# A change to a kernel

A Trainium2 kernel in raw Bass. Each change is traced through the code before it is run; then its result is given, and at the end why.

## The inputs

From the reference program:

~~~python
kernel_name = 'mk_xattn_ffn_d1_seqx_r4_00b82a'
~~~

The reference program's inputs, by name, type and shape:

~~~text
x: float32 [8, 100, 512]
ctx_2048: float32 [8, 361, 512]
L0_xattn_Wq: float32 [512, 512]
L0_xattn_Wk: float32 [512, 512]
L0_xattn_Wv: float32 [512, 512]
L0_ffn_gate_w: float32 [16, 512]
L0_ffn_w_gate: float32 [16, 352, 512]
L0_ffn_w_up: float32 [16, 352, 512]
L0_ffn_w_down: float32 [16, 512, 352]
~~~

## The kernel

This version passes the check below. Parts that the changes do not touch are left out, as marked.

~~~python
from contextlib import ExitStack
import concourse.bass as bass
from concourse import mybir
F32 = mybir.dt.float32
F32R = mybir.dt.float32r
F16 = mybir.dt.float16
ALU = mybir.AluOpType
ACT = mybir.ActivationFunctionType
AX = mybir.AxisListType
P = 128
LN_EPS = 1e-5
RMS_EPS = 1e-6
TOP_K = 6
def xattn_moe_program(nc, x, ctx_t, w_kvq, gate_t, w_moe, eye, out_t):
    B, N, D = x.shape
    _, _, KT, M = ctx_t.shape
    E = gate_t.shape[2]
    TILES = w_moe.shape[0]
    FE = TILES * P // E
    H = 32
    HD = D // H
    HV = HD + 1
    T = B * N
    NH = T // 2
    MT = [(0, P), (P, P), (2 * P, M - 2 * P)]
    PAIRS = H // 2
    HG = 4
    GH = H // HG
    UNITS = HG * len(MT)
    KQ = 4
    TR = 9
    PER = 11
    EPER = PER * P // FE
    ITER = TILES // PER
    assert PER * P == EPER * FE and ITER * PER == TILES and D == KT * P and T == 2 * NH
    GROUPS = [(0, 4), (4, 8), (8, 11)]
    HSLOT = [0, 1, 2, 3, 4, 5, 6, 7, 1, 2, 3]
    WR = 4
    CASES = [(0, 0), (0, 1), (1, 0)]
    scratch = nc.dram_tensor("combine_scratch", (E, T), F32, kind="Internal").ap()
    with ExitStack() as ctx:
        def sem(name):
            return ctx.enter_context(nc.semaphore(name))
        def tensors(stack):
            return (lambda name, shape, dt=F32: stack.enter_context(nc.sbuf_tensor(name, shape, dt)),
                    lambda name, shape, dt=F32: stack.enter_context(nc.psum_tensor(name, shape, dt)))
        staging = ExitStack()
        sb, _ = tensors(staging)
        w_raw = sb("w_raw", [P, 3, KT, D])
        staging.close()
        sb, _ = tensors(ctx)
        y_sum = sb("y_sum", [P, KT, T])
        h_parts = [sb("h_hi", [P, KT, T], F32R), sb("h_lo", [P, KT, T], F32R)]
        id32 = sb("id32", [P, P])
        id16 = sb("id16", [P, P], F16)
        gate_w = sb("gate_w", [P, KT, E])
        cw = sb("cw", [N, E])
        cw_t = sb("cw_t", [E, T])
        minus_half = sb("minus_half", [P, H])
        rms_eps = sb("rms_eps", [P, H])
        ln_eps = sb("ln_eps", [P, 1])
        carrier = sb("carrier", [1, 1])
        att = ExitStack()
        sb, ps = tensors(att)
        w_parts = [sb("w_hi", [P, 3, KT, D], F32R), sb("w_lo", [P, 3, KT, D], F32R)]
        c_raw = sb("c_raw", [P, KT, M])
        c_parts = [sb("c_hi", [P, KT, M], F32R), sb("c_lo", [P, KT, M], F32R)]
        xin = sb("xin", [N, D])
        xres = sb("xres", [N, D])
        xn = sb("xn", [N, D])
        xt = sb("xt", [P, KT, N])
        x_parts = [sb("xt_hi", [P, KT, N], F32R), sb("xt_lo", [P, KT, N], F32R)]
        stats_x, mv_x, rstd_xb = sb("stats_x", [N, 6]), sb("mv_x", [N, 2]), sb("rstd_xb", [N, 2])
        stats_h, mv_h, rstd_hb = sb("stats_h", [N, 6]), sb("mv_h", [N, 2]), sb("rstd_hb", [N, 2])
        sq = sb("sq", [P, D])
        ss = sb("ss", [P, 2, H])
        ms = sb("ms", [P, H])
        rinv = sb("rinv", [P, 2, H])
        kn = sb("kn", [P, D])
        stack4 = [sb(f"stack4_{i}", [P, H, 4, HD], F16) for i in range(2)]
        k_t = [sb(f"k_t{i}", [P, PAIRS, M], F16) for i in range(2)]
        q_blk = [sb(f"q_blk{i}", [P, PAIRS, 2 * N], F16) for i in range(2)]
        v_ext = [sb(f"v_ext{i}", [P, 3, H, HV]) for i in range(2)]
        probs = [sb(f"probs{i}", [P, GH * N]) for i in range(2)]
        o_inv = sb("o_inv", [N, 2, GH])
        x1 = [sb(f"x1_{i}", [N, D]) for i in range(2)]
        hn = sb("hn", [N, D])
        ht = sb("ht", [P, KT, N])
        lg = sb("lg", [N, E])
# ... lines 90 to 102 left out
        sb, ps = tensors(ctx)
# ... lines 104 to 113 left out
        y_bank = ps("y_bank", [P, 4, 512])
        eye_in, gate_in = sem("eye_in"), sem("gate_in")
        w_in = [sem(f"w_in{i}") for i in range(3)]
        ctx_in, x_in, xres_in = sem("ctx_in"), sem("x_in"), sem("xres_in")
        consts = sem("consts")
        id16_made = sem("id16_made")
        w_hi_made, w_lo_made = sem("w_hi_made"), sem("w_lo_made")
        c_hi_made, c_lo_made = sem("c_hi_made"), sem("c_lo_made")
        bn_x, var_x, rstd_x, xn_made = sem("bn_x"), sem("var_x"), sem("rstd_x"), sem("xn_made")
        xt_made, x_hi_made, x_lo_made = sem("xt_made"), sem("x_hi_made"), sem("x_lo_made")
        kq_done, v_done = sem("kq_done"), sem("v_done")
        sq_made, ss_made, ms_made, rinv_made = sem("sq_made"), sem("ss_made"), sem("ms_made"), sem("rinv_made")
        kn_made, p_hi_made, p_lo_made = sem("kn_made"), sem("p_hi_made"), sem("p_lo_made")
        v_copied = sem("v_copied")
        tr_done, tr_used = sem("tr_done"), sem("tr_used")
        scores_done, probs_made, pv_done, o_normed = sem("scores_done"), sem("probs_made"), sem("pv_done"), sem("o_normed")
        o_inv_made, x1_made = sem("o_inv_made"), sem("x1_made")
        bn_h, var_h, rstd_h, hn_made = sem("bn_h"), sem("var_h"), sem("rstd_h"), sem("hn_made")
        ht_done, ht_made, h_hi_made, h_lo_made = sem("ht_done"), sem("ht_made"), sem("h_hi_made"), sem("h_lo_made")
        x1t_done, x1t_made = sem("x1t_done"), sem("x1t_made")
        lg_done, lg_made, negm_made, pexp_made = sem("lg_done"), sem("lg_made"), sem("negm_made"), sem("pexp_made")
        gate_step, cw_made, cwt_done, cwt_made = sem("gate_step"), sem("cw_made"), sem("cwt_done"), sem("cwt_made")
        rest_made = sem("rest_made")
        scratch_written = sem("scratch_written")
        raw_in = [sem(f"raw_in{i}") for i in range(WR)]
        cwb_in = [sem(f"cwb_in{i}") for i in range(EPER)]
        gu_hi_made, gu_lo_made, dn_hi_made, dn_lo_made = sem("gu_hi_made"), sem("gu_lo_made"), sem("dn_hi_made"), sem("dn_lo_made")
        g_done, u_done = sem("g_done"), sem("u_done")
        silu_made, gu_mult, af_made, a_hi_made, a_lo_made = sem("silu_made"), sem("gu_mult"), sem("af_made"), sem("a_hi_made"), sem("a_lo_made")
        y_done, y_added, out_written = sem("y_done"), sem("y_added"), sem("out_written")
        block = ctx.enter_context(nc.Block())
        def wait(eng, semaphore, value):
            if not isinstance(value, int) or value > 0:
                eng.wait_ge(semaphore, value)
        def carry_wait():
            nc.vector.memset(carrier[:, :], 0.0)
        def batches(eng, one):
            one(None, 1, 0, None)
            one(0, 0, 1, None)
            with eng.Fori(0, (B - 2) // 2) as i:
                one(i * 2 + 1, 1, i * 2 + 2, i * 2)
                one(i * 2 + 2, 0, i * 2 + 3, i * 2 + 1)
            one(B - 1, 1, None, B - 2)
        def hidden_tiles(eng, one, group):
            def round_(i, more):
                for p in range(1, PER):
                    one(i, p)
                    if p == 4:
                        group(i, 0)
                    if p == 8:
                        group(i, 1)
                if more:
                    one(i + 1, 0)
                group(i, 2)
# ... lines 168 to 171 left out
        ITEM = [(0, MT[0][1]), (0, MT[1][1]), (2, N), (0, MT[2][1])]
        LAST_TR = [2, 5, 7, 9]
        def parts_free(n, item):
            return TR * n + LAST_TR[item - 2] - (TR if item < 2 else 0)
        def slot_user(p):
            return p - WR if p >= WR else max(q for q in range(PER) if q % WR == p % WR) - PER
        def loads(i, p):
            return i * len([q for q in range(PER) if q % WR == p % WR]) + p // WR + 1
        def cw_segments(p):
            cuts = {0, P} | {e * FE - p * P for e in range(EPER) if 0 < e * FE - p * P < P}
            if 32 in cuts:
                cuts.add(64)
            cuts = sorted(cuts)
            return [(a, b, (p * P + a) // FE) for a, b in zip(cuts, cuts[1:])]
        @block.sync
        def _(sp):
            sp.dma_start(c_raw[:, :, :], ctx_t[0]).then_inc(ctx_in, 16)
            for j in range(3):
                sp.dma_start(w_raw[:, j, :, :], w_kvq[:, j, :, :]).then_inc(w_in[j], 16)
            sp.dma_start(id32[:, :], eye).then_inc(eye_in, 16)
            sp.dma_start(xin[:, :], x[0]).then_inc(x_in, 16)
            sp.dma_start(gate_w[:, :, :], gate_t).then_inc(gate_in, 16)
            with sp.Fori(1, B) as n:
                sp.wait_ge(c_hi_made, n)
                sp.wait_ge(c_lo_made, n)
                sp.dma_start(c_raw[:, :, :], ctx_t[bass.ds(n, 1)].rearrange("o p k m -> (o p) k m")).then_inc(ctx_in, 16)
                sp.wait_ge(xn_made, n)
                sp.dma_start(xin[:, :], x[bass.ds(n, 1)].rearrange("o t d -> (o t) d")).then_inc(x_in, 16)
            sp.wait_ge(kq_done, KQ * B)
            sp.wait_ge(v_done, 3 * B)
            for t in range(WR):
                sp.dma_start(raw[t][:, :], w_moe[t]).then_inc(raw_in[t], 16)
            sp.wait_ge(cwt_made, B)
            sp.dma_start(scratch, cw_t[:, :]).then_inc(scratch_written, 16)
            sp.wait_ge(scratch_written, 16)
            for e in range(EPER):
                sp.dma_start(cw_b[e][:, :], scratch[e].partition_broadcast(P)).then_inc(cwb_in[e], 16)
            def load_round(i, last):
                for q in range(PER - WR if last else PER):
                    p = (q + WR) % PER
                    j = i + (q + WR) // PER
                    user = slot_user(p) + PER * j
                    sp.wait_ge(dn_hi_made, user + 1)
                    sp.wait_ge(dn_lo_made, user + 1)
                    sp.dma_start(raw[p % WR][:, :], w_moe[bass.ds(i * PER + (q + WR), 1)].rearrange("o p n -> (o p) n"))\
                      .then_inc(raw_in[p % WR], 16)
                    for e in range(EPER):
                        last_tile = ((e + 1) * FE - 1) // P
                        if q == min(last_tile + 1, PER - 1) and not last:
                            sp.wait_ge(af_made, (i * PER + last_tile + 1) * 2)
                            sp.dma_start(cw_b[e][:, :], scratch[bass.ds(i * EPER + (EPER + e), 1)]
                                         .rearrange("o t -> (o t)").partition_broadcast(P)).then_inc(cwb_in[e], 16)
            with sp.Fori(0, ITER - 1) as i:
                load_round(i, False)
            load_round(ITER - 1, True)
            for idx in range(2 * KT):
                dt, half = idx // 2, idx % 2
                sp.wait_ge(y_added, 3 * 2 * KT * ITER - 2 * KT + idx + 1)
                sp.dma_start(out_t[dt, :, half * NH:(half + 1) * NH], y_sum[:, dt, half * NH:(half + 1) * NH])\
                  .then_inc(out_written, 16)
            sp.wait_ge(out_written, 16 * 2 * KT)
        @block.gpsimd
        def _(pool):
            pool.dma_start(xres[:, :], x[0]).then_inc(xres_in, 16)
            nc.gpsimd.memset(minus_half[:, :], -0.5).then_inc(consts, 1)
            nc.gpsimd.memset(rms_eps[:, :], RMS_EPS).then_inc(consts, 1)
            nc.gpsimd.memset(ln_eps[:, :], LN_EPS).then_inc(consts, 1)
            for i in range(2):
                nc.gpsimd.memset(q_blk[i][:, :, :], 0.0).then_inc(consts, 1)
                nc.gpsimd.memset(v_ext[i][:, :, :, :], 1.0).then_inc(consts, 1)
            nc.gpsimd.memset(sc_ext[:, E:E + 1], -1.0).then_inc(consts, 1)
            nc.gpsimd.memset(sc_ext[:, E + 1:E + 2], -2.0).then_inc(consts, 1)
            nc.gpsimd.memset(top_s[:, TOP_K:TOP_K + 1], -1.0).then_inc(consts, 1)
            nc.gpsimd.memset(top_s[:, TOP_K + 1:8], -2.0).then_inc(consts, 1)
            pool.wait_ge(consts, 3)
            def norm_scale(n, i):
                rows = ITEM[i][1]
                pool.wait_ge(ss_made, KQ * n + (i + 1))
                nc.gpsimd.tensor_tensor(ms[0:rows, :], ss[0:rows, i % 2, :], rms_eps[0:rows, :], ALU.add).then_inc(ms_made, 1)
                pool.wait_ge(ms_made, KQ * n + (i + 1))
                wait(pool, kn_made, KQ * n + (i - 1))
                nc.gpsimd.tensor_tensor(rinv[0:rows, i % 2, :], ms[0:rows, :], minus_half[0:rows, :],
                                        ALU.pow).then_inc(rinv_made, 1)
            def layer_scale(t, mv, out, var_made, stat_made, scale_made):
                pool.wait_ge(stat_made, (t + 1) * 2)
                nc.gpsimd.tensor_tensor(out[:, 0:1], mv[:, 1:2], ln_eps[0:N, :], ALU.add).then_inc(var_made, 1)
                pool.wait_ge(var_made, t + 1)
                nc.gpsimd.tensor_tensor(out[:, 1:2], out[:, 0:1], minus_half[0:N, 0:1], ALU.pow).then_inc(scale_made, 1)
            def one(b, par, n, c):
                if c is not None:
                    layer_scale(c, mv_h, rstd_hb, var_h, bn_h, rstd_h)
                    pool.wait_ge(x1_made, c + 1)
                    nc.gpsimd.dma_start(xres[:, :], x[bass.ds(c + 1, 1)].rearrange("o t d -> (o t) d")).then_inc(xres_in, 16)
                if n is not None:
                    norm_scale(n, 0)
                    layer_scale(n, mv_x, rstd_xb, var_x, bn_x, rstd_x)
                    for i in (1, 2, 3):
                        norm_scale(n, i)
            batches(pool, one)
            layer_scale(B - 1, mv_h, rstd_hb, var_h, bn_h, rstd_h)
        @block.scalar
        def _(act):
            def split_w(j):
                act.wait_ge(w_in[j], 16)
                nc.scalar.activation(w_parts[0][:, j, :, :], w_raw[:, j, :, :], ACT.Copy).then_inc(w_hi_made, 1)
            def exps(b, j):
                rows = MT[j % 3][1]
                act.wait_ge(scores_done, b * UNITS + (j + 1))
                wait(act, pv_done, b * UNITS + (j - 1))
                nc.scalar.activation(probs[j % 2][0:rows, :].rearrange("p (a t) -> p a t", a=2),
                                     s_bank[0:rows, :, 0:4 * N], ACT.Exp, scale=float(HD) ** -0.5).then_inc(probs_made, 1)
            def squares(n, i):
                rows = ITEM[i][1]
                act.wait_ge(kq_done, KQ * n + (i + 1))
                wait(act, ss_made, KQ * n + i)
                nc.scalar.activation(sq[0:rows, :], kq_bank[0:rows, i % 2, :], ACT.Square,
                                     scale=float(HD) ** -0.5).then_inc(sq_made, 1)
            def part_hi(n, i):
                step, rows = ITEM[i]
                act.wait_ge(kn_made, KQ * n + (i + 1))
                wait(act, tr_done, parts_free(n, i))
                src = kn[0:rows, :].rearrange("p (h d) -> p h d", d=HD).unsqueeze(2).broadcast_to([rows, H, 2, HD])
                dst = stack4[i % 2][0:rows, :, 0:4:2, :] if step else stack4[i % 2][0:rows, :, 0:2, :]
                nc.scalar.activation(dst, src, ACT.Copy).then_inc(p_hi_made, 1)
            def copy_v(n, mt, par):
                rows = MT[mt][1]
                act.wait_ge(v_done, n * 3 + (mt + 1))
                wait(act, pv_done, (n - 1) * UNITS)
                if isinstance(n, int):
                    act.wait_ge(consts, 7)
                nc.scalar.activation(v_ext[par][0:rows, mt, :, 0:HD], v_bank[0:rows, :].rearrange("p (h d) -> p h d", d=HD),
                                     ACT.Copy).then_inc(v_copied, 1)
            def q_block(n, r, par):
                act.wait_ge(tr_done, n * TR + (6 + r))
                wait(act, scores_done, (n - 1) * UNITS)
                src = tr_bank[:, :].rearrange("p (a t) -> p a t", a=8)
                for h in range(2):
                    last = nc.scalar.activation(q_blk[par][64 * h:64 * h + 64, 8 * r:8 * r + 8, h * N:(h + 1) * N],
                                                src[64 * h:64 * h + 64, :, 0:N], ACT.Copy)
                last.then_inc(tr_used, 1)
            def one(b, par, n, c):
                q = 1 - par
                for j in range(UNITS):
                    if b is not None:
                        exps(b, j)
                    if n is not None:
                        if j == 0:
                            if isinstance(n, int) and n == 0:
                                split_w(0)
                            act.wait_ge(ctx_in, (n + 1) * 16)
                            wait(act, kq_done, n * KQ)
                            wait(act, v_done, n * 3)
                            nc.scalar.activation(c_parts[0][:, :, :], c_raw[:, :, :], ACT.Copy).then_inc(c_hi_made, 1)
                            if isinstance(n, int) and n == 0:
                                split_w(1)
                        if j == 1:
                            squares(n, 0)
                        if j == 2:
                            part_hi(n, 0)
                            copy_v(n, 0, q)
                            if isinstance(n, int) and n == 0:
                                split_w(2)
                        if j == 3:
                            squares(n, 1)
                        if j == 4:
                            part_hi(n, 1)
                            copy_v(n, 1, q)
                            act.wait_ge(xt_made, n + 1)
                            wait(act, kq_done, n * KQ - 1)
                            nc.scalar.activation(x_parts[0][:, :, :], xt[:, :, :], ACT.Copy).then_inc(x_hi_made, 1)
                        if j == 5:
                            squares(n, 2)
                        if j == 6:
                            part_hi(n, 2)
                            squares(n, 3)
                        if j == 7:
                            part_hi(n, 3)
                            copy_v(n, 2, q)
                            q_block(n, 0, q)
                        if j == 8:
                            q_block(n, 1, q)
                    if c is not None:
                        tail(c, j)
            def tail(c, j):
                if j == 4:
                    act.wait_ge(ht_made, c + 1)
                    nc.scalar.activation(h_parts[0][:, :, bass.ds(c * N, N)], ht[:, :, :], ACT.Copy).then_inc(h_hi_made, 1)
                if j == 7:
                    act.wait_ge(negm_made, c + 1)
                    nc.scalar.activation(pexp[:, :], lg[:, :], ACT.Exp, bias=neg_m[:, :],
                                         accum_out=pinv[:, 0:1]).then_inc(pexp_made, 1)
            batches(act, one)
            def split_gu(i, p):
                act.wait_ge(raw_in[p % WR], loads(i, p) * 16)
                nc.scalar.activation(gu_parts[p % WR][0][:, :, :, :].rearrange("p a k f -> p (a k f)"),
                                     raw[p % WR][:, 0:2 * D], ACT.Copy).then_inc(gu_hi_made, 1)
            split_gu(0, 0)
            split_gu(0, 1)
            for j in range(UNITS):
                tail(B - 1, j)
            act.wait_ge(cw_made, B)
            def silu(t, half):
                act.wait_ge(g_done, t * 2 + (half + 1))
                wait(act, gu_mult, t * 2 + (half - 1))
                nc.scalar.activation(act_g[half][:, :], g_bank[:, half, 0:NH], ACT.Silu).then_inc(silu_made, 1)
            def tile(i, p):
                t = i * PER + p
                if p + 2 < PER or not isinstance(i, int) or i < ITER - 1:
                    split_gu(i + (p + 2) // PER, (p + 2) % PER)
                for half in range(2):
                    silu(t, half)
                    act.wait_ge(af_made, t * 2 + (half + 1))
                    nc.scalar.activation(a_parts[HSLOT[p]][0][:, half * NH:(half + 1) * NH], act_f[half][:, :],
                                         ACT.Copy).then_inc(a_hi_made, 1)
                nc.scalar.activation(dn_parts[HSLOT[p]][0][:, :], raw[p % WR][:, 2 * D:3 * D], ACT.Copy).then_inc(dn_hi_made, 1)
            hidden_tiles(act, tile, lambda i, g: None)
        @block.vector
        def _(dve):
            def split_w(j):
                dve.wait_ge(w_hi_made, j + 1)
                nc.vector.tensor_tensor(w_parts[1][:, j, :, :], w_raw[:, j, :, :], w_parts[0][:, j, :, :].bitcast(F32),
                                        ALU.subtract).then_inc(w_lo_made, 1)
            def sums(n, i):
                rows = ITEM[i][1]
                dve.wait_ge(sq_made, KQ * n + (i + 1))
                wait(dve, ms_made, KQ * n + (i - 1))
                nc.vector.tensor_reduce(ss[0:rows, i % 2, :], sq[0:rows, :].rearrange("p (h d) -> p h d", d=HD),
                                        AX.X, ALU.add).then_inc(ss_made, 1)
            def normed(n, i):
                step, rows = ITEM[i]
                dve.wait_ge(rinv_made, KQ * n + (i + 1))
                wait(dve, p_hi_made, KQ * n + i)
                scale = rinv[0:rows, i % 2, :].unsqueeze(2).broadcast_to([rows, H, HD])
                nc.vector.tensor_tensor(kn[0:rows, :].rearrange("p (h d) -> p h d", d=HD),
                                        kq_bank[0:rows, i % 2, :].rearrange("p (h d) -> p h d", d=HD),
                                        scale, ALU.mult).then_inc(kn_made, 1)
                dve.wait_ge(p_hi_made, KQ * n + (i + 1))
                src = kn[0:rows, :].rearrange("p (h d) -> p h d", d=HD).unsqueeze(2).broadcast_to([rows, H, 2, HD])
                hi = stack4[i % 2][0:rows, :, 0:4:2, :] if step else stack4[i % 2][0:rows, :, 0:2, :]
                lo = stack4[i % 2][0:rows, :, 1:4:2, :] if step else stack4[i % 2][0:rows, :, 2:4, :]
                nc.vector.tensor_tensor(lo, src, hi, ALU.subtract).then_inc(p_lo_made, 1)
            def k_block(n, mt, r, par, which):
                r0, rows = MT[mt]
                dve.wait_ge(tr_done, n * TR + which)
                wait(dve, scores_done, (n - 1) * UNITS)
                nc.vector.tensor_copy(k_t[par][:, 8 * r:8 * r + 8, r0:r0 + rows],
                                      tr_bank[:, :].rearrange("p (a t) -> p a t", a=8)[:, :, 0:rows]).then_inc(tr_used, 1)
            def o_norm(b, g, par):
                dve.wait_ge(pv_done, b * UNITS + 3 * (g + 1))
                acc = o_bank[0:N, g % 2, 0:GH * HV].rearrange("p (h v) -> p h v", v=HV)
                wait(dve, o_normed, b * HG + (g - 1))
                nc.vector.reciprocal(o_inv[:, g % 2, :].unsqueeze(2), acc[:, :, HD:HV]).then_inc(o_inv_made, 1)
                dve.wait_ge(o_inv_made, b * HG + (g + 1))
                nc.vector.tensor_tensor(x1[par][:, g * GH * HD:(g + 1) * GH * HD].rearrange("p (h d) -> p h d", d=HD),
                                        acc[:, :, 0:HD], o_inv[:, g % 2, :].unsqueeze(2).broadcast_to([N, GH, HD]),
                                        ALU.mult).then_inc(o_normed, 1)
            def layer_stats(t, src, stats, mv, made):
                nc.vector.bn_stats(stats[:, :], src).then_inc(made, 1)
                dve.wait_ge(made, t * 2 + 1)
                carry_wait()
                nc.vector.bn_aggr(mv[:, :], stats[:, :]).then_inc(made, 1)
            def one(b, par, n, c):
                q = 1 - par
                for j in range(UNITS):
                    if c is not None and j < 3:
                        tail(c, j, q)
                    if b is not None and j in (4, 7, 10):
                        o_norm(b, j // 3 - 1, par)
                    if n is not None:
                        prepare(n, j, q)
                    if c is not None and j >= 3:
                        tail(c, j, q)
            def prepare(n, j, q):
                if j == 0:
                    if isinstance(n, int) and n == 0:
                        split_w(0)
                    dve.wait_ge(c_hi_made, n + 1)
                    nc.vector.tensor_tensor(c_parts[1][:, :, :], c_raw[:, :, :], c_parts[0][:, :, :].bitcast(F32),
                                            ALU.subtract).then_inc(c_lo_made, 1)
                    if isinstance(n, int) and n == 0:
                        split_w(1)
                if j == 1:
                    sums(n, 0)
                    dve.wait_ge(x_in, (n + 1) * 16)
                    layer_stats(n, xin[:, :], stats_x, mv_x, bn_x)
                if j == 2:
                    normed(n, 0)
                    dve.wait_ge(rstd_x, n + 1)
                    wait(dve, tr_done, (n - 1) * TR + 3)
                    nc.vector.tensor_scalar(xn[:, :], xin[:, :], mv_x[:, 0:1], rstd_xb[:, 1:2],
                                            ALU.subtract, ALU.mult).then_inc(xn_made, 1)
                    if isinstance(n, int) and n == 0:
                        split_w(2)
                        dve.wait_ge(eye_in, 16)
                        nc.vector.tensor_copy(id16[:, :], id32[:, :]).then_inc(id16_made, 1)
                if j == 3:
                    k_block(n, 0, 0, q, 1)
                    sums(n, 1)
                if j == 4:
                    normed(n, 1)
                    k_block(n, 0, 1, q, 2)
                    dve.wait_ge(tr_done, n * TR + 3)
                    wait(dve, x_hi_made, n)
                    nc.vector.tensor_copy(xt[:, :, :].rearrange("p k t -> p (k t)"),
                                          tr_bank[:, :].bitcast(F32)[:, 0:KT * N]).then_inc(xt_made, 1)
# ... lines 477 to 492 left out
            def tail(c, j, par):
                if j == 0:
                    o_norm(c, 3, par)
                    dve.wait_ge(xres_in, (c + 1) * 16)
                    dve.wait_ge(o_normed, (c + 1) * HG)
                    nc.vector.tensor_tensor(x1[par][:, :], x1[par][:, :], xres[:, :], ALU.add).then_inc(x1_made, 1)
                    dve.wait_ge(x1_made, c + 1)
                    layer_stats(c, x1[par][:, :], stats_h, mv_h, bn_h)
                if j == 1:
                    dve.wait_ge(rstd_h, c + 1)
                    nc.vector.tensor_scalar(hn[:, :], x1[par][:, :], mv_h[:, 0:1], rstd_hb[:, 1:2],
                                            ALU.subtract, ALU.mult).then_inc(hn_made, 1)
                if j == 3:
                    dve.wait_ge(ht_done, c + 1)
                    nc.vector.tensor_copy(ht[:, :, :].rearrange("p k t -> p (k t)"), v_bank[:, 0:KT * N]).then_inc(ht_made, 1)
                if j == 4:
                    dve.wait_ge(h_hi_made, c + 1)
                    nc.vector.tensor_tensor(h_parts[1][:, :, bass.ds(c * N, N)], ht[:, :, :],
                                            h_parts[0][:, :, bass.ds(c * N, N)].bitcast(F32), ALU.subtract).then_inc(h_lo_made, 1)
                if j == 5:
                    dve.wait_ge(x1t_done, c + 1)
                    nc.vector.tensor_copy(y_sum[:, :, bass.ds(c * N, N)],
                                          v_bank[:, 0:KT * N].rearrange("p (k t) -> p k t", k=KT)).then_inc(x1t_made, 1)
                if j == 6:
                    dve.wait_ge(lg_done, c + 1)
                    nc.vector.tensor_copy(lg[:, :], v_bank[0:N, 0:E]).then_inc(lg_made, 1)
                    dve.wait_ge(lg_made, c + 1)
                    carry_wait()
                    nc.vector.max(top_l[:, :], lg[:, :]).then_inc(gate_step, 1)
                    dve.wait_ge(gate_step, c * 5 + 1)
                    nc.vector.tensor_scalar(neg_m[:, :], top_l[:, 0:1], -1.0, None, ALU.mult).then_inc(negm_made, 1)
                if j == 7:
                    dve.wait_ge(pexp_made, c + 1)
                    nc.vector.reciprocal(pinv[:, 1:2], pinv[:, 0:1]).then_inc(gate_step, 1)
                    dve.wait_ge(gate_step, c * 5 + 2)
                    nc.vector.tensor_scalar(sc_ext[:, 0:E], pexp[:, :], pinv[:, 1:2], None, ALU.mult).then_inc(gate_step, 1)
                    dve.wait_ge(gate_step, c * 5 + 3)
                    dve.wait_ge(consts, 11)
                    carry_wait()
                    nc.vector.max(top_l[:, :], sc_ext[:, 0:E]).then_inc(gate_step, 1)
                    dve.wait_ge(gate_step, c * 5 + 4)
                    nc.vector.tensor_copy(top_s[:, 0:TOP_K], top_l[:, 0:TOP_K]).then_inc(gate_step, 1)
                    dve.wait_ge(gate_step, c * 5 + 5)
                    carry_wait()
                    nc.vector.match_replace(rest[:, :], top_s[:, :], sc_ext[:, :], 0.0).then_inc(rest_made, 1)
                    dve.wait_ge(rest_made, c + 1)
                    nc.vector.tensor_tensor(cw[:, :], sc_ext[:, 0:E], rest[:, 0:E], ALU.subtract).then_inc(cw_made, 1)
                if j == 8:
                    dve.wait_ge(cwt_done, c + 1)
                    nc.vector.tensor_copy(cw_t[:, bass.ds(c * N, N)], v_bank[0:E, 0:N]).then_inc(cwt_made, 1)
            batches(dve, one)
            def split_gu(i, p):
                dve.wait_ge(gu_hi_made, i * PER + (p + 1))
                nc.vector.tensor_tensor(gu_parts[p % WR][1][:, :, :, :].rearrange("p a k f -> p (a k f)"), raw[p % WR][:, 0:2 * D],
                                        gu_parts[p % WR][0][:, :, :, :].rearrange("p a k f -> p (a k f)").bitcast(F32),
                                        ALU.subtract).then_inc(gu_lo_made, 1)
# ... lines 549 to 552 left out
            def tile(i, p):
# ... lines 554 to 556 left out
                for half in range(2):
# ... lines 558 to 560 left out
                    dve.wait_ge(u_done, k)
                    nc.vector.tensor_tensor(act_u[half][:, :], act_g[half][:, :], u_bank[:, half, 0:NH], ALU.mult).then_inc(gu_mult, 1)
                    dve.wait_ge(gu_mult, k)
                    wait(dve, a_hi_made, k - 2)
                    segments = cw_segments(p)
                    for n, (r0, r1, e) in enumerate(segments):
# ... lines 567 to 577 left out
            def add_group(i, g):
                for idx in range(2 * KT):
                    dt, half = idx // 2, idx % 2
                    k = i * (6 * KT) + (2 * KT * g + idx + 1)
                    dve.wait_ge(y_done, k)
                    y = y_sum[:, dt, half * NH:(half + 1) * NH]
                    nc.vector.tensor_tensor(y, y, y_bank[:, idx % 4, 0:NH], ALU.add).then_inc(y_added, 1)
            hidden_tiles(dve, tile, add_group)
        @block.tensor
        def _(pe):
            def project(out, rows, lhs, w, col):
                for k in range(KT):
                    for s, (a, b) in enumerate(CASES):
                        last = nc.tensor.matmul(out, lhs[a][:, k, col:col + rows], w_parts[b][:, w, k, :],
                                                start=(k == 0 and s == 0), stop=(k == KT - 1 and s == 2))
                return last
            def project_k(n, mt, i):
                if mt == 0:
                    pe.wait_ge(c_hi_made, n + 1)
                    pe.wait_ge(c_lo_made, n + 1)
                    pe.wait_ge(w_lo_made, 1)
                wait(pe, kn_made, KQ * n + (i - 1))
                project(kq_bank[0:MT[mt][1], i % 2, :], MT[mt][1], c_parts, 0, MT[mt][0]).then_inc(kq_done, 1)
            def project_q(n):
                pe.wait_ge(x_hi_made, n + 1)
                pe.wait_ge(x_lo_made, n + 1)
                pe.wait_ge(w_lo_made, 3)
                wait(pe, kn_made, KQ * n + 1)
                project(kq_bank[0:N, 0, :], N, x_parts, 2, 0).then_inc(kq_done, 1)
            def project_v(n, mt):
                pe.wait_ge(w_lo_made, 2)
                project(v_bank[0:MT[mt][1], :], MT[mt][1], c_parts, 1, MT[mt][0]).then_inc(v_done, 1)
            def bank_free(n, which):
                wait(pe, tr_used, n * (TR - 1) + (which if which < 3 else which - 1))
                wait(pe, xt_made, n + (1 if which >= 3 else 0))
            def stack_transposes(n, i, r, which):
                rows = ITEM[i][1]
                pe.wait_ge(id16_made, 1)
                pe.wait_ge(p_lo_made, KQ * n + (i + 1))
                bank_free(n, which)
                for a in range(8):
                    pair = stack4[i % 2][0:rows, 2 * (8 * r + a):2 * (8 * r + a) + 2, :, :].rearrange("p h s d -> p (h s d)")
                    last = nc.tensor.transpose(tr_bank[:, a * P:a * P + rows], pair, id16[0:rows, 0:rows])
                last.then_inc(tr_done, 1)
            def scores(b, j, par):
                g, mt = j // 3, j % 3
                r0, rows = MT[mt]
                wait(pe, probs_made, b * UNITS + j)
                if j == 0:
                    pe.wait_ge(tr_used, (b + 1) * (TR - 1))
                    pe.wait_ge(xt_made, b + 1)
                for a in range(4):
                    last = nc.tensor.matmul(s_bank[0:rows, a // 2, (a % 2) * 2 * N:(a % 2 + 1) * 2 * N],
                                            k_t[par][:, 4 * g + a, r0:r0 + rows], q_blk[par][:, 4 * g + a, :],
                                            start=True, stop=True)
                last.then_inc(scores_done, 1)
            def values(b, j, par):
                g, mt = j // 3, j % 3
                rows = MT[mt][1]
# ... lines 637 to 639 left out
                if mt == 0:
                    wait(pe, o_normed, b * HG + (g - 1))
                for h in range(GH):
                    last = nc.tensor.matmul(o_bank[0:N, g % 2, h * HV:(h + 1) * HV], probs[j % 2][0:rows, h * N:(h + 1) * N],
                                            v_ext[par][0:rows, mt, g * GH + h, :], start=(mt == 0 and h == 0), stop=(mt == 2),
                                            skip_group_check=True)
                last.then_inc(pv_done, 1)
            def one(b, par, n, c):
                q = 1 - par
                for j in range(UNITS):
# ... lines 650 to 653 left out
                    if n is not None:
                        if j == 1:
                            project_k(n, 0, 0)
                        if j == 2:
                            wait(pe, v_copied, n * 3)
                            if c is not None:
                                pe.wait_ge(x1_made, c + 1)
# ... lines 661 to 667 left out
                    if n is not None:
                        if j == 4:
# ... lines 670 to 674 left out
                            project_v(n, 1)
                            pe.wait_ge(xn_made, n + 1)
                            bank_free(n, 2)
                            for k in range(KT):
# ... lines 679 to 705 left out
                    if b is not None and j > 0:
                        values(b, j - 1, par)
            def tail_early(c, j, par):
                if j == 3:
                    pe.wait_ge(hn_made, c + 1)
                    pe.wait_ge(eye_in, 16)
                    for k in range(KT):
                        last = nc.tensor.transpose(v_bank[:, k * N:(k + 1) * N], hn[:, k * P:(k + 1) * P], id32[0:N, 0:N])
                    last.then_inc(ht_done, 1)
            def tail_late(c, j, par):
                if j == 5:
                    pe.wait_ge(ht_made, c + 1)
                    for k in range(KT):
                        last = nc.tensor.transpose(v_bank[:, k * N:(k + 1) * N], x1[par][:, k * P:(k + 1) * P], id32[0:N, 0:N])
                    last.then_inc(x1t_done, 1)
                if j == 6:
                    pe.wait_ge(x1t_made, c + 1)
                    pe.wait_ge(gate_in, 16)
                    for k in range(KT):
                        last = nc.tensor.matmul(v_bank[0:N, 0:E], ht[:, k, :], gate_w[:, k, :], start=(k == 0), stop=(k == KT - 1))
                    last.then_inc(lg_done, 1)
            def tail_last(c, j):
                if j == 8:
                    pe.wait_ge(lg_made, c + 1)
                    pe.wait_ge(cw_made, c + 1)
                    nc.tensor.transpose(v_bank[0:E, 0:N], cw[:, :], id32[0:N, 0:N]).then_inc(cwt_done, 1)
# ... lines 732 to 738 left out
            def gate_up(i, p, half):
                t = i * PER + p
                pe.wait_ge(gu_lo_made, t + 1)
                w = gu_parts[p % WR]
                for s, (bank, freed, done) in enumerate(((g_bank, silu_made, g_done), (u_bank, gu_mult, u_done))):
                    wait(pe, freed, t * 2 + (half - 1))
                    for k in range(KT):
                        for m, (a, b) in enumerate(CASES):
                            last = nc.tensor.matmul(bank[:, half, 0:NH], w[a][:, s, k, :], h_parts[b][:, k, half * NH:(half + 1) * NH],
                                                    start=(k == 0 and m == 0), stop=(k == KT - 1 and m == 2))
                    last.then_inc(done, 1)
            def tile(i, p):
                gate_up(i, p, 0)
                if isinstance(i, int) and i == 0 and p == 0:
                    tail_last(B - 1, 8)
                gate_up(i, p, 1)
# ... lines 755 to 770 left out
def kernel(x, ctx_2048, L0_xattn_Wq, L0_xattn_Wk, L0_xattn_Wv, L0_ffn_gate_w, L0_ffn_w_gate, L0_ffn_w_up, L0_ffn_w_down):
# ... lines 772 to 774 left out
    B, N, D = x.shape
    M = ctx_2048.shape[1]
    E, F, _ = L0_ffn_w_gate.shape
    KT, TILES = D // P, E * F // P
    def k_major(w):
        return np.asarray(w).T.reshape(KT, P, -1).transpose(1, 0, 2)
# ... lines 781 to 783 left out
    def hidden_major(w):
        return np.asarray(w).reshape(TILES, P, KT, P).transpose(0, 3, 2, 1).reshape(TILES, P, KT * P)
# ... lines 786 to 793 left out
    aps = [nc.dram_tensor(name, a.shape, mybir.dt.from_np(a.dtype), kind="ExternalInput").ap() for name, a in ins.items()]
    out = nc.dram_tensor("out_t", (KT, P, B * N), F32, kind="ExternalOutput").ap()
# ... lines 796 to 799 left out
~~~

## The check

Each version is built for the chip and then run in the instruction-level simulator with its race detector on. The run must end, and the outputs must be finite and agree with the reference within bounds. A version can fail by a data race, a semaphore race, a deadlock, NaN or inf, wrong values, a read of memory that it has not written, or a refusal by the build. The simulator fills memory that was never written with NaN and refuses most reads of bytes that still belong to an earlier tile. The race detector takes semaphore waits and drains, with what follows from them, as order. Queue order serves between TensorE's matmuls and transposes, except in the row-tile case below; on another engine it does not order a compute instruction's write after an earlier compute instruction's read, whatever the distance. It also counts as data races, when nothing orders them, two engines on one PSUM bank and 32-partition quadrant, reads included; two matmuls from different row tiles of one tiling mode into one bank and quadrant; and two Pool instructions in which different Q7 cores both read or both write the same 16 partitions, the cores being counted from each operand's start partition. A wait on an engine's compute instruction covers its earlier compute instructions. Most reads of SBUF or PSUM bytes last written under another tensor's name are refused, padding included.

## Change 1, to the kernel above

~~~diff
--- before.py
+++ after.py
@@ -56,8 +56,7 @@
         gate_w = sb("gate_w", [P, KT, E])
         cw = sb("cw", [N, E])
         cw_t = sb("cw_t", [E, T])
-        minus_half = sb("minus_half", [P, H])
-        rms_eps = sb("rms_eps", [P, H])
+        rms_eps = sb("rms_eps", [P, 1])
         ln_eps = sb("ln_eps", [P, 1])
         carrier = sb("carrier", [1, 1])
         att = ExitStack()
@@ -70,11 +69,12 @@
         xn = sb("xn", [N, D])
         xt = sb("xt", [P, KT, N])
         x_parts = [sb("xt_hi", [P, KT, N], F32R), sb("xt_lo", [P, KT, N], F32R)]
-        stats_x, mv_x, rstd_xb = sb("stats_x", [N, 6]), sb("mv_x", [N, 2]), sb("rstd_xb", [N, 2])
-        stats_h, mv_h, rstd_hb = sb("stats_h", [N, 6]), sb("mv_h", [N, 2]), sb("rstd_hb", [N, 2])
+        stats_x, mv_x, sc_x = sb("stats_x", [N, 6]), sb("mv_x", [N, 2]), sb("sc_x", [N, 5])
+        stats_h, mv_h, sc_h = sb("stats_h", [N, 6]), sb("mv_h", [N, 2]), sb("sc_h", [N, 5])
         sq = sb("sq", [P, D])
         ss = sb("ss", [P, 2, H])
-        ms = sb("ms", [P, H])
+        ln_k, rs_k = sb("ln_k", [P, H]), sb("rs_k", [P, H])
+        nt_k, nu_k = sb("nt_k", [P, H]), sb("nu_k", [P, H])
         rinv = sb("rinv", [P, 2, H])
         kn = sb("kn", [P, D])
         stack4 = [sb(f"stack4_{i}", [P, H, 4, HD], F16) for i in range(2)]
@@ -119,21 +119,22 @@
         id16_made = sem("id16_made")
         w_hi_made, w_lo_made = sem("w_hi_made"), sem("w_lo_made")
         c_hi_made, c_lo_made = sem("c_hi_made"), sem("c_lo_made")
-        bn_x, var_x, rstd_x, xn_made = sem("bn_x"), sem("var_x"), sem("rstd_x"), sem("xn_made")
+        bn_x, ln_x, rs_x, newton_x, xn_made = sem("bn_x"), sem("ln_x"), sem("rs_x"), sem("newton_x"), sem("xn_made")
         xt_made, x_hi_made, x_lo_made = sem("xt_made"), sem("x_hi_made"), sem("x_lo_made")
         kq_done, v_done = sem("kq_done"), sem("v_done")
-        sq_made, ss_made, ms_made, rinv_made = sem("sq_made"), sem("ss_made"), sem("ms_made"), sem("rinv_made")
+        sq_made, ss_made, ln_made, rs_made = sem("sq_made"), sem("ss_made"), sem("ln_made"), sem("rs_made")
+        newton_k, rinv_made = sem("newton_k"), sem("rinv_made")
         kn_made, p_hi_made, p_lo_made = sem("kn_made"), sem("p_hi_made"), sem("p_lo_made")
         v_copied = sem("v_copied")
         tr_done, tr_used = sem("tr_done"), sem("tr_used")
         scores_done, probs_made, pv_done, o_normed = sem("scores_done"), sem("probs_made"), sem("pv_done"), sem("o_normed")
         o_inv_made, x1_made = sem("o_inv_made"), sem("x1_made")
-        bn_h, var_h, rstd_h, hn_made = sem("bn_h"), sem("var_h"), sem("rstd_h"), sem("hn_made")
+        bn_h, ln_h, rs_h, newton_h, hn_made = sem("bn_h"), sem("ln_h"), sem("rs_h"), sem("newton_h"), sem("hn_made")
         ht_done, ht_made, h_hi_made, h_lo_made = sem("ht_done"), sem("ht_made"), sem("h_hi_made"), sem("h_lo_made")
         x1t_done, x1t_made = sem("x1t_done"), sem("x1t_made")
         lg_done, lg_made, negm_made, pexp_made = sem("lg_done"), sem("lg_made"), sem("negm_made"), sem("pexp_made")
         gate_step, cw_made, cwt_done, cwt_made = sem("gate_step"), sem("cw_made"), sem("cwt_done"), sem("cwt_made")
-        rest_made = sem("rest_made")
+        rest_made, sc_x_made, sc_h_made = sem("rest_made"), sem("sc_x_made"), sem("sc_h_made")
         scratch_written = sem("scratch_written")
         raw_in = [sem(f"raw_in{i}") for i in range(WR)]
         cwb_in = [sem(f"cwb_in{i}") for i in range(EPER)]
@@ -233,7 +234,6 @@
         @block.gpsimd
         def _(pool):
             pool.dma_start(xres[:, :], x[0]).then_inc(xres_in, 16)
-            nc.gpsimd.memset(minus_half[:, :], -0.5).then_inc(consts, 1)
             nc.gpsimd.memset(rms_eps[:, :], RMS_EPS).then_inc(consts, 1)
             nc.gpsimd.memset(ln_eps[:, :], LN_EPS).then_inc(consts, 1)
             for i in range(2):
@@ -243,32 +243,11 @@
             nc.gpsimd.memset(sc_ext[:, E + 1:E + 2], -2.0).then_inc(consts, 1)
             nc.gpsimd.memset(top_s[:, TOP_K:TOP_K + 1], -1.0).then_inc(consts, 1)
             nc.gpsimd.memset(top_s[:, TOP_K + 1:8], -2.0).then_inc(consts, 1)
-            pool.wait_ge(consts, 3)
-            def norm_scale(n, i):
-                rows = ITEM[i][1]
-                pool.wait_ge(ss_made, KQ * n + (i + 1))
-                nc.gpsimd.tensor_tensor(ms[0:rows, :], ss[0:rows, i % 2, :], rms_eps[0:rows, :], ALU.add).then_inc(ms_made, 1)
-                pool.wait_ge(ms_made, KQ * n + (i + 1))
-                wait(pool, kn_made, KQ * n + (i - 1))
-                nc.gpsimd.tensor_tensor(rinv[0:rows, i % 2, :], ms[0:rows, :], minus_half[0:rows, :],
-                                        ALU.pow).then_inc(rinv_made, 1)
-            def layer_scale(t, mv, out, var_made, stat_made, scale_made):
-                pool.wait_ge(stat_made, (t + 1) * 2)
-                nc.gpsimd.tensor_tensor(out[:, 0:1], mv[:, 1:2], ln_eps[0:N, :], ALU.add).then_inc(var_made, 1)
-                pool.wait_ge(var_made, t + 1)
-                nc.gpsimd.tensor_tensor(out[:, 1:2], out[:, 0:1], minus_half[0:N, 0:1], ALU.pow).then_inc(scale_made, 1)
             def one(b, par, n, c):
                 if c is not None:
-                    layer_scale(c, mv_h, rstd_hb, var_h, bn_h, rstd_h)
                     pool.wait_ge(x1_made, c + 1)
                     nc.gpsimd.dma_start(xres[:, :], x[bass.ds(c + 1, 1)].rearrange("o t d -> (o t) d")).then_inc(xres_in, 16)
-                if n is not None:
-                    norm_scale(n, 0)
-                    layer_scale(n, mv_x, rstd_xb, var_x, bn_x, rstd_x)
-                    for i in (1, 2, 3):
-                        norm_scale(n, i)
             batches(pool, one)
-            layer_scale(B - 1, mv_h, rstd_hb, var_h, bn_h, rstd_h)
         @block.scalar
         def _(act):
             def split_w(j):
@@ -286,6 +265,18 @@
                 wait(act, ss_made, KQ * n + i)
                 nc.scalar.activation(sq[0:rows, :], kq_bank[0:rows, i % 2, :], ACT.Square,
                                      scale=float(HD) ** -0.5).then_inc(sq_made, 1)
+            def rsqrt_guess(src, eps, ln_out, rs_out, ready, need, ln_sem, rs_sem, t):
+                act.wait_ge(ready, need)
+                nc.scalar.activation(ln_out, src, ACT.Ln, bias=eps).then_inc(ln_sem, 1)
+                act.wait_ge(ln_sem, t)
+                nc.scalar.activation(rs_out, ln_out, ACT.Exp, scale=-0.5).then_inc(rs_sem, 1)
+            def norm_guess(n, i):
+                rows = ITEM[i][1]
+                t = KQ * n + (i + 1)
+                rsqrt_guess(ss[0:rows, i % 2, :], rms_eps[0:rows, :], ln_k[0:rows, :], rs_k[0:rows, :],
+                            ss_made, t, ln_made, rs_made, t)
+            def layer_guess(t, mv, sc, bn, ln_sem, rs_sem):
+                rsqrt_guess(mv[:, 1:2], ln_eps[0:N, :], sc[:, 0:1], sc[:, 1:2], bn, (t + 1) * 2, ln_sem, rs_sem, t + 1)
             def part_hi(n, i):
                 step, rows = ITEM[i]
                 act.wait_ge(kn_made, KQ * n + (i + 1))
@@ -298,7 +289,7 @@
                 act.wait_ge(v_done, n * 3 + (mt + 1))
                 wait(act, pv_done, (n - 1) * UNITS)
                 if isinstance(n, int):
-                    act.wait_ge(consts, 7)
+                    act.wait_ge(consts, 6)
                 nc.scalar.activation(v_ext[par][0:rows, mt, :, 0:HD], v_bank[0:rows, :].rearrange("p (h d) -> p h d", d=HD),
                                      ACT.Copy).then_inc(v_copied, 1)
             def q_block(n, r, par):
@@ -314,6 +305,8 @@
                 for j in range(UNITS):
                     if b is not None:
                         exps(b, j)
+                    if c is not None and j == 0:
+                        layer_guess(c, mv_h, sc_h, bn_h, ln_h, rs_h)
                     if n is not None:
                         if j == 0:
                             if isinstance(n, int) and n == 0:
@@ -326,6 +319,8 @@
                                 split_w(1)
                         if j == 1:
                             squares(n, 0)
+                            norm_guess(n, 0)
+                            layer_guess(n, mv_x, sc_x, bn_x, ln_x, rs_x)
                         if j == 2:
                             part_hi(n, 0)
                             copy_v(n, 0, q)
@@ -333,6 +328,7 @@
                                 split_w(2)
                         if j == 3:
                             squares(n, 1)
+                            norm_guess(n, 1)
                         if j == 4:
                             part_hi(n, 1)
                             copy_v(n, 1, q)
@@ -341,9 +337,11 @@
                             nc.scalar.activation(x_parts[0][:, :, :], xt[:, :, :], ACT.Copy).then_inc(x_hi_made, 1)
                         if j == 5:
                             squares(n, 2)
+                            norm_guess(n, 2)
                         if j == 6:
                             part_hi(n, 2)
                             squares(n, 3)
+                            norm_guess(n, 3)
                         if j == 7:
                             part_hi(n, 3)
                             copy_v(n, 2, q)
@@ -360,6 +358,7 @@
                     act.wait_ge(negm_made, c + 1)
                     nc.scalar.activation(pexp[:, :], lg[:, :], ACT.Exp, bias=neg_m[:, :],
                                          accum_out=pinv[:, 0:1]).then_inc(pexp_made, 1)
+            act.wait_ge(consts, 2)
             batches(act, one)
             def split_gu(i, p):
                 act.wait_ge(raw_in[p % WR], loads(i, p) * 16)
@@ -367,6 +366,7 @@
                                      raw[p % WR][:, 0:2 * D], ACT.Copy).then_inc(gu_hi_made, 1)
             split_gu(0, 0)
             split_gu(0, 1)
+            layer_guess(B - 1, mv_h, sc_h, bn_h, ln_h, rs_h)
             for j in range(UNITS):
                 tail(B - 1, j)
             act.wait_ge(cw_made, B)
@@ -394,11 +394,24 @@
             def sums(n, i):
                 rows = ITEM[i][1]
                 dve.wait_ge(sq_made, KQ * n + (i + 1))
-                wait(dve, ms_made, KQ * n + (i - 1))
+                wait(dve, newton_k, 2 * (KQ * n + (i - 1)))
                 nc.vector.tensor_reduce(ss[0:rows, i % 2, :], sq[0:rows, :].rearrange("p (h d) -> p h d", d=HD),
                                         AX.X, ALU.add).then_inc(ss_made, 1)
+            def newton(src, eps, y, t1, t2, out, steps, done, t):
+                nc.vector.scalar_tensor_tensor(t1, src, eps, y, ALU.add, ALU.mult).then_inc(steps, 1)
+                dve.wait_ge(steps, t * 2 + 1)
+                nc.vector.scalar_tensor_tensor(t2, t1, -0.5, y, ALU.mult, ALU.mult).then_inc(steps, 1)
+                dve.wait_ge(steps, t * 2 + 2)
+                nc.vector.scalar_tensor_tensor(out, t2, 1.5, y, ALU.add, ALU.mult).then_inc(done, 1)
+            def layer_newton(t, mv, sc, rs_sem, steps, done):
+                dve.wait_ge(rs_sem, t + 1)
+                newton(mv[:, 1:2], LN_EPS, sc[:, 1:2], sc[:, 2:3], sc[:, 3:4], sc[:, 4:5], steps, done, t)
+                dve.wait_ge(done, t + 1)
             def normed(n, i):
                 step, rows = ITEM[i]
+                dve.wait_ge(rs_made, KQ * n + (i + 1))
+                newton(ss[0:rows, i % 2, :], RMS_EPS, rs_k[0:rows, :], nt_k[0:rows, :], nu_k[0:rows, :],
+                       rinv[0:rows, i % 2, :], newton_k, rinv_made, KQ * n + i)
                 dve.wait_ge(rinv_made, KQ * n + (i + 1))
                 wait(dve, p_hi_made, KQ * n + i)
                 scale = rinv[0:rows, i % 2, :].unsqueeze(2).broadcast_to([rows, H, HD])
@@ -456,9 +469,9 @@
                     layer_stats(n, xin[:, :], stats_x, mv_x, bn_x)
                 if j == 2:
                     normed(n, 0)
-                    dve.wait_ge(rstd_x, n + 1)
+                    layer_newton(n, mv_x, sc_x, rs_x, newton_x, sc_x_made)
                     wait(dve, tr_done, (n - 1) * TR + 3)
-                    nc.vector.tensor_scalar(xn[:, :], xin[:, :], mv_x[:, 0:1], rstd_xb[:, 1:2],
+                    nc.vector.tensor_scalar(xn[:, :], xin[:, :], mv_x[:, 0:1], sc_x[:, 4:5],
                                             ALU.subtract, ALU.mult).then_inc(xn_made, 1)
                     if isinstance(n, int) and n == 0:
                         split_w(2)
@@ -499,8 +512,8 @@
                     dve.wait_ge(x1_made, c + 1)
                     layer_stats(c, x1[par][:, :], stats_h, mv_h, bn_h)
                 if j == 1:
-                    dve.wait_ge(rstd_h, c + 1)
-                    nc.vector.tensor_scalar(hn[:, :], x1[par][:, :], mv_h[:, 0:1], rstd_hb[:, 1:2],
+                    layer_newton(c, mv_h, sc_h, rs_h, newton_h, sc_h_made)
+                    nc.vector.tensor_scalar(hn[:, :], x1[par][:, :], mv_h[:, 0:1], sc_h[:, 4:5],
                                             ALU.subtract, ALU.mult).then_inc(hn_made, 1)
                 if j == 3:
                     dve.wait_ge(ht_done, c + 1)
@@ -527,7 +540,7 @@
                     dve.wait_ge(gate_step, c * 5 + 2)
                     nc.vector.tensor_scalar(sc_ext[:, 0:E], pexp[:, :], pinv[:, 1:2], None, ALU.mult).then_inc(gate_step, 1)
                     dve.wait_ge(gate_step, c * 5 + 3)
-                    dve.wait_ge(consts, 11)
+                    dve.wait_ge(consts, 10)
                     carry_wait()
                     nc.vector.max(top_l[:, :], sc_ext[:, 0:E]).then_inc(gate_step, 1)
                     dve.wait_ge(gate_step, c * 5 + 4)
~~~

### Trace

1. The diff, hunk by hunk.
 - Constants: `minus_half` goes; `rms_eps` shrinks from [P, H] to [P, 1].
 - Attention tensors: `rstd_xb`/`rstd_hb` [N, 2] become `sc_x`/`sc_h` [N, 5]; `ms` becomes `ln_k`, `rs_k`, `nt_k`, `nu_k`, each [P, H].
 - Semaphores: five removed, eleven added.
 - Pool: one `consts` increment and all rsqrt work removed, with `pool.wait_ge(consts, 3)`; the xres DMA stays.
 - Scalar: Ln then Exp guesses after each `squares`, plus layer guesses; `consts` thresholds 6 and 2.
 - Vector: `sums` waits `newton_k`; a three-instruction Newton step comes before `kn`, `xn` and `hn`; `consts` 10.

2. Constant counts. The increments are now rms_eps 1, ln_eps 2, q_blk0 3, v_ext0 4, q_blk1 5, v_ext1 6, sc_ext 7 and 8, top_s 9 and 10. Thresholds 2, 6 and 10 are the old 3, 7 and 11 less the dropped `minus_half`. `act.wait_ge(consts, 2)` stands before `batches(act, one)`, so both bias tensors are written, under their own names, before the first Ln.

3. Legality. `bias=eps` is a [rows, 1] pointer operand in SBUF, which the Trainium skill's ScalarE page allows. Ln's sources, `ss` and `mv`, are fp32 SBUF. Each `scalar_tensor_tensor` takes an immediate and two SBUF tensors starting at partition 0, so the quadrant hazard does not arise. No added instruction touches PSUM, so no bank pairing is new.

4. Arithmetic. With v = src + eps and y = exp(-0.5 ln v): t1 = v·y, t2 = -0.5·v·y², out = (1.5 + t2)·y. That is one Newton step for v^-0.5. `squares` scales by HD^-0.5, so `ss` is the mean square; eps is RMS_EPS or LN_EPS in both Ln and Newton. The step squares the guess's small relative error, so the loose ScalarE tables do no harm. v is positive, so Ln gives no NaN.

5. Is `ss` overwritten early? `sums(n, i)` writes slot i % 2, last read by item i-2's Ln and `newton`. For item index t, `newton_k` reaches 2(t+1). For i-2 that is 2(KQ·n+i-1), exactly the new wait. At n=0, i=2 the value is 2, item 0's two steps; at n=1, i=0 it is 6, items 0 to 2. That Newton had waited `rs_made`, which follows Ln. Closed by `wait(dve, newton_k, 2 * (KQ * n + (i - 1)))`.

6. Can Ln of item i overwrite `ln_k` while Exp of i-1 reads it on the same engine? Queue order would not serve. `squares(i)` is issued after Exp(i-1); `sums(i)` waits `sq_made`, which covers Exp(i-1), and Ln(i) waits that `ss_made`. This chain orders the write.

7. Can Exp of item i overwrite `rs_k` while `newton(i-1)` reads it? `part_hi(n, i-1)` waits `kn_made` KQ·n+i, and `kn` comes after that Newton. On Scalar, part_hi 0, 1 and 2 are at j=2, 4 and 6, before guesses 1, 2 and 3 at j=3, 5 and 6; `part_hi(n, 2)` is printed above `norm_guess(n, 3)`. Across batches part_hi 3 is at j=7, before the next batch's j=1. Ordered without the left-out DVE lines.

8. `nt_k`, `nu_k` and `rinv` on DVE. Inside a step, `steps` 2t+1 and 2t+2 are waited before each dependent read, and `rinv_made` KQ·n+i+1 before `kn`. Across items, `nt_k`'s reader was covered by `steps` 2t+2 and `nu_k`'s by the `rinv_made` wait. `rinv[i%2]` was last read by `kn(i-2)`; `rs_made(i)` follows Scalar's `kn_made(i-1)` wait, which covers it. The removed Pool wait is thus replaced.

9. Layer scalars. Ln(n) on `sc_x[:, 0:1]` waits `bn_x` 2(n+1), from a DVE instruction after the previous `newton`, which waited `rs_x`: the earlier Exp and the earlier reads of column 1 are done. `bn_aggr` overwriting `mv_x` follows `x_in` 16(n+1), whose DMA waited `xn_made` n, so the last `xn` has read `mv_x` and column 4. For `sc_h`, DVE waits `ht_done`, after PE's `hn_made` wait, before the next `bn_h`. `layer_newton` waits `sc_x_made` or `sc_h_made` t+1 before column 4 is used. Newton's read of `mv` follows DVE's own write through `bn` and `rs`.

10. Deadlock, prologue (n=0). Scalar j=1 issues squares(0,0), waits `ss_made` 1, then `bn_x` 2. DVE j=1 makes both without needing anything later from Scalar. DVE j=2 waits `rs_made` 1, makes `kn`, waits `p_hi_made` 1 (Scalar j=2), then `rs_x` 1, already issued at j=1. No cycle.

11. Deadlock, middle trip. Scalar j=0 issues exps(b,0), then waits `bn_h` 2(c+1). DVE's tail(c,0) comes first in its j=0 and needs `pv_done` 12(c+1), hence the last exps of batch c, issued one trip earlier. Could PE wait first for `c_hi_made`, which Scalar now issues after this? `project_k` also waits `c_lo_made`, which DVE issues after tail(c,0), so PE already had to finish those values first. DVE j=1 needs `rs_h`, issued at Scalar j=0.

12. Scalar j=3 now waits for sums(n,1), behind k_block's `tr_done` 9n+1. PE can run through scores(b,4), because exps(b,3) was issued before this wait. Parts of `prepare` and PE's `one` are left out, so the places of sums 2 and 3 are not read. But normed(n,2) and normed(n,3) were already needed by Scalar's j=6 and j=7, so those sums cannot depend on later Scalar work. exps(b,5) and exps(b,6) are issued before guesses 2 and 3 wait.

13. Last trip. After `split_gu(0, 0)` and `split_gu(0, 1)`, Scalar runs `layer_guess(B - 1, ...)`, needing `bn_h` 2B; those splits wait only on `raw_in`, released by `kq_done` and `v_done`. DVE needs `rs_h` B. The DVE lines around this call are left out, but a DVE split placed before the tail would find `gu_hi_made` already issued.

14. Pool's DMA. Without layer_scale, `pool.wait_ge(x1_made, c + 1)` still covers the add that reads `xres`, and the add itself waited `xres_in` 16(c+1).

15. Space. The constants shrink by about 252 bytes and the attention set grows by about 408, a net of about 160 bytes; the total cannot be formed. The overlaid MoE tensors are partly left out, but the tail's tensors keep or raise their offset from the attention base, so `sc_h` is no nearer a low overlay than `rstd_hb` was.

16. Forecast. No printed line gives a fault. The riskiest access is Exp's write of the single `rs_k`, closed by `act.wait_ge(kn_made, KQ * n + (i + 1))` in `part_hi`; next is Scalar's new wait on DVE mid-unit, where exps is issued first. The version is expected to pass, with doubt left for unseen lines.

Verdict before the run: it passes the check (chance of passing: 87 in 100).

### Result

The version passed the check.

## Why change 1 passed

A near version failed with a data race:

~~~text
RaceCondition: Single-core race (core 0)
READ(rms_eps) without proper synchronization with prior op WRITE(rms_eps) which is Pool instruction #6, but this READ is only synchronized with Pool instructions through #4.
Prior Instruction I-299 :  PL Memset out=[dt.float32@rms_eps_set:[[1, 128], [1, 1]]] mode=Const constant=897988541  update:S[consts]++1
Current Instruction I-347 : ACT Activation wait:S[ss_made]>=1 out=[dt.float32@ln_k_set:[[32, 128], [1, 32]]] in=[dt.float32@ss_set:[[64, 128], [1, 32]], dt.float32@rms_eps_set:[[1, 128], [1, 1]], 1, 0] func=ActivationFunctionType.Ln  update:S[ln_made]++1
~~~

From that version to this one:

~~~diff
--- before.py
+++ after.py
@@ -359,4 +359,5 @@
                     nc.scalar.activation(pexp[:, :], lg[:, :], ACT.Exp, bias=neg_m[:, :],
                                          accum_out=pinv[:, 0:1]).then_inc(pexp_made, 1)
+            act.wait_ge(consts, 2)
             batches(act, one)
             def split_gu(i, p):
~~~

The easiest place to break was the new bias operand. Before the change only Pool read `rms_eps` and `ln_eps`, behind `pool.wait_ge(consts, 3)`. The change removes that wait and moves the reads to ScalarE, where `rsqrt_guess` passes `bias=eps` to the Ln activation. Pool's memset is another engine's write, so a semaphore has to order it.

The line that does so is `act.wait_ge(consts, 2)`, placed before `batches(act, one)`. With `minus_half` gone, the first two `consts` increments are those of `rms_eps` and `ln_eps`.

The near version differs only by that line. Its message pairs the Pool memset of `rms_eps` (I-299, Pool instruction #6) with the first Ln (I-347), ordered only through Pool #4. The Ln's own wait, `ss_made`, leads through DVE to `squares`, never to the memset. `act.wait_ge(consts, 6)` comes too late: `copy_v(n, 0, q)` runs at j == 2, after `norm_guess(n, 0)` at j == 1. The `ln_eps` read in `layer_guess(n, mv_x, ...)`, also at j == 1, was likely exposed the same way; the message does not name it.

The deciding rule, that waits give order between engines, comes from the check's rules and the message.

On a chip. No chip run of this version is shown, and a pass in the simulator leaves that open.

The trace in hindsight. The forecast was right. Step 2 decided it: it recounted `consts` to thresholds 2, 6 and 10 and named `act.wait_ge(consts, 2)` as the guard before the first Ln. Step 16 ranked the single `rs_k` buffer as riskiest; the near run broke at the bias operand, which step 2 had closed.

Steps 12, 13 and 15 rested partly on left-out lines. Step 12's "cannot depend on later Scalar work" was inferred: exps(b,6) is issued between guess 2 and `part_hi(n, 2)`, and exps(b,7) between guess 3 and `part_hi(n, 3)`, so the earlier need alone does not prove it. The pass settles those doubts about deadlock and the overlay for the simulator.

To carry over. When a computation moves to another engine, list every constant it reads and check that the new engine waits for the memset before its first read, since the old engine's wait goes with the removed code.
